# A change to a kernel

A Trainium2 kernel in Tile for eight cores. Each change is traced through the code before it is run; then its result is given, and at the end why.

## The inputs

From the reference program:

~~~python
kernel_name = 'mk_rec_standalone_d1_rec_r8_ec5f32'
_drawn_inputs = setup_float32
def setup_float32(seed: int=0):
    np.random.seed(seed)
    _w = jnp.asarray
    def _rec_inputs():
        import jax
        import jax.numpy as jnp
        _rk = jax.random.key(0)
        r_x0 = jax.random.bernoulli(jax.random.fold_in(_rk, 1), 1e-05, (1024, 12500)).astype(jnp.float32)
        r_x1 = jax.random.bernoulli(jax.random.fold_in(_rk, 2), 2e-05, (1024, 6250)).astype(jnp.float32)
        r_x2 = jax.random.bernoulli(jax.random.fold_in(_rk, 3), 5e-05, (1024, 2500)).astype(jnp.float32)
        r_x3 = jax.random.bernoulli(jax.random.fold_in(_rk, 4), 0.0001, (1024, 1250)).astype(jnp.float32)
        r_x4 = jax.random.bernoulli(jax.random.fold_in(_rk, 5), 0.0002, (1024, 625)).astype(jnp.float32)
        r_x5 = jax.random.bernoulli(jax.random.fold_in(_rk, 6), 0.0005, (1024, 250)).astype(jnp.float32)
        r_x6 = jax.random.bernoulli(jax.random.fold_in(_rk, 7), 0.001, (1024, 1000)).astype(jnp.float32)
        r_x7 = jax.random.bernoulli(jax.random.fold_in(_rk, 8), 0.002, (1024, 500)).astype(jnp.float32)
        r_x8 = jax.random.bernoulli(jax.random.fold_in(_rk, 9), 0.005, (1024, 200)).astype(jnp.float32)
        r_x9 = jax.random.bernoulli(jax.random.fold_in(_rk, 10), 0.01, (1024, 100)).astype(jnp.float32)
        return (r_x0, r_x1, r_x2, r_x3, r_x4, r_x5, r_x6, r_x7, r_x8, r_x9)
    r_x0, r_x1, r_x2, r_x3, r_x4, r_x5, r_x6, r_x7, r_x8, r_x9 = _rec_inputs()
    def _L0_rec_setup():
        import jax, jax.numpy as jnp
        import numpy as np
        VOCABS = [12500, 6250, 2500, 1250, 625, 250, 1000, 500, 200, 100]
        BATCH = 1024
        EMB_DIM = 64
        key = jax.random.key(0)
        inp = {}
        for i, v in enumerate(VOCABS):
            key, k_idx, k_w = jax.random.split(key, 3)
            idx = jax.random.randint(k_idx, (BATCH,), 0, v)
            inp[f'x{i}'] = jax.nn.one_hot(idx, v, dtype=jnp.float32)
            inp[f'w{i}'] = jax.random.normal(k_w, (v, EMB_DIM), dtype=jnp.float32) * 0.05
        return inp
    _L0_rec_all = _L0_rec_setup()
    _L0_rec_in = {k: v for k, v in _L0_rec_all.items() if k in ('w0', 'w1', 'w2', 'w3', 'w4', 'w5', 'w6', 'w7', 'w8', 'w9')}
    del _L0_rec_all
    return {'r_x0': r_x0, 'r_x1': r_x1, 'r_x2': r_x2, 'r_x3': r_x3, 'r_x4': r_x4, 'r_x5': r_x5, 'r_x6': r_x6, 'r_x7': r_x7, 'r_x8': r_x8, 'r_x9': r_x9, 'L0_rec_w0': _L0_rec_in['w0'], 'L0_rec_w1': _L0_rec_in['w1'], 'L0_rec_w2': _L0_rec_in['w2'], 'L0_rec_w3': _L0_rec_in['w3'], 'L0_rec_w4': _L0_rec_in['w4'], 'L0_rec_w5': _L0_rec_in['w5'], 'L0_rec_w6': _L0_rec_in['w6'], 'L0_rec_w7': _L0_rec_in['w7'], 'L0_rec_w8': _L0_rec_in['w8'], 'L0_rec_w9': _L0_rec_in['w9']}
def setup_float32(seed=0):
    import zlib
    import numpy as np
    out = dict(_drawn_inputs(seed))
    spreads = {}
    factors = {}
    for name, (base, spread) in spreads.items():
        noise = np.random.default_rng([zlib.crc32(name.encode()), seed]).standard_normal(out[name].shape)
        drawn = base * np.exp(spread * noise) if base else spread * noise
        out[name] = jnp.asarray(drawn.astype(out[name].dtype))
    for name, factor in factors.items():
        out[name] = (out[name] * factor).astype(out[name].dtype)
    return out
def setup_inputs():
    return {k: jnp.asarray(v).astype(jnp.bfloat16) for k, v in setup_float32(0).items()}
~~~

## The kernel

This version passes the check below.

~~~python
import math
import numpy as np
from concourse import bass, mybir
from concourse.libnrt import PhysicalAddress, get_dma_mask_from_physical, logical_to_physical_core_id
BF = mybir.dt.bfloat16
F32 = mybir.dt.float32
U32 = mybir.dt.uint32
ET = mybir.EngineType
ACTF = mybir.ActivationFunctionType
ALU = mybir.AluOpType
V = [12500, 6250, 2500, 1250, 625, 250, 1000, 500, 200, 100]
NH = 8
XW = 896
NXT = 4
NPS = 3
ROLE = [0, 6, 7, 1, 2, 3, 4, 5]
STAGED = (6, 7)
FIRST = {6: (0, 1, 4, 5), 7: (0, 4, 5)}
THEN = {6: (7, 6, 2, 3), 7: (1, 2, 3, "7a", "6a", 7, 6)}
EARLY = {6: 64, 7: 192}
FROM = {6: (192, 512), 7: (192 + 64, 192 + 256)}
APART = (2, 3, 6, 7)
MINE = {6: {7: range(1, 5), 6: (0, 5, 6)}, 7: {"7a": range(1, 4), "6a": (0,), 7: (4,), 6: (5, 6)}}
END = 1000
def input_shard_spec():
    return {}
class Part:
    def __init__(self, table, off, g0, starts, width, lo=0, hi=None):
        self.t, self.off, self.g0, self.starts, self.width = table, off, g0, starts, width
        self.lo, self.hi = lo, hi
def plan(role):
    if role == 0:
        segs = [(0, 5), (320, 5), (640, 1)]
        parts = [(0, 0, 0, [9940 + 640 * g for g in range(4)], 640), (9, 640, 0, [0, 25, 50, 75], 25)]
    elif role <= 5:
        segs = [(512, 5), (0, 4), (256, 4)]
        base, wd, t = {1: (0, 828, 0), 2: (3312, 828, 0), 3: (6624, 829, 0), 4: (0, 782, 1), 5: (3122, 782, 1)}[role]
        parts = [(t, 0, 0, [base + wd * g for g in range(4)], wd)]
    elif role == 6:
        segs = [(0, 5), (320, 5), (640, 4)]
        parts = [
            (2, 0, 0, [0, 625, 1250, 1875], 625),
            (7, 640, 0, [0, 244], 256),
            (8, 640, 2, [0], 256),
        ]
    else:
        segs = [(0, 5), (320, 5), (640, 4)]
        parts = [
            (3, 0, 0, [0, 310, 620, 930], 320),
            (4, 320, 0, [0, 310], 320),
            (5, 320, 2, [0], 256),
            (6, 640, 0, [0, 248, 496, 744], 256),
        ]
    return segs, parts
SLOTS = {
    0: [(9, [(2, 0, 128)]), (0, [(0, 0, 128), (1, 0, 128)])],
    6: [(2, [(0, 0, 128), (1, 0, 128)]), (7, [(2, 0, 64)]), (8, [(2, 64, 32)])],
    7: [(3, [(0, 0, 128)]), (4, [(1, 0, 64)]), (5, [(1, 64, 32)]), (6, [(2, 0, 128)])],
}
ROWS = {7: 252}
SENDS = {6: [(0, 1, 192), (1, 2, 512)], 7: [(0, 4, 256)]}
def x_loads(role, h):
    segs, parts = plan(role)
    out = []
    for t, off, g0, starts, wd in parts:
        stride = starts[1] - starts[0] if len(starts) > 1 else 0
        groups = [(g0, starts, wd)]
        if h == NH - 1 and starts[-1] + wd > V[t]:
            groups = [(g0, starts[:-1], wd)] if len(starts) > 1 else []
            groups.append((g0 + len(starts) - 1, starts[-1:], V[t] - starts[-1]))
        for gg, ss, ww in groups:
            mine = [i for i, (c, n) in enumerate(segs) if c < off + ww and off < c + 64 * n]
            cuts = [[i] for i in mine]
            if role == 6 and 0 < h < 3:
                cuts = [mine]
            for cut in cuts:
                a = max(off, segs[cut[0]][0])
                c, n = segs[cut[-1]]
                b = min(off + ww, c + 64 * n)
                out.append((cut, t, a, gg, len(ss), stride, ss[0] + a - off, b - a))
    return out
def x_pads(role, h):
    segs, _ = plan(role)
    width = max(c + 64 * n for c, n in segs)
    holes = []
    for g in range(4):
        cov = sorted((a, a + wd) for _, _, a, gg, ng, _, _, wd in x_loads(role, h) if gg <= g < gg + ng)
        at = 0
        for a, b in cov + [(width, width)]:
            if a > at:
                holes.append([g, 1, at, a])
            at = max(at, b)
    if {(a, b) for _, _, a, b in holes} and all((0, 1) and sum(1 for q in holes if q[2:] == p[2:]) == 4 for p in holes):
        return [[0, 4, a, b] for a, b in sorted({(a, b) for _, _, a, b in holes})]
    return holes
def w_plan(role):
    segs, parts = plan(role)
    loads, zeroed, masks = [], set(), {}
    for t, off, g0, starts, wd in parts:
        for si, (c, n) in enumerate(segs):
            if not (c < off + wd and off < c + 64 * n):
                continue
            run, lo = 2 * n, c - off
            d = starts[1] - starts[0] if len(starts) > 1 else 0
            cut = ROWS.get(t, wd)
            full = [g for g, s in enumerate(starts) if s + lo + 32 * run <= V[t] and (g or cut == wd)]
            if len(starts) < 4 or len(full) < len(starts):
                zeroed.add(si)
            if full:
                loads.append((si, 32 * (g0 + full[0]), 32 * len(full), t, starts[full[0]] + lo, d, len(full), run))
            for g in range(len(starts)):
                if g in full:
                    continue
                first = starts[g] + lo
                rows = min(V[t] - first, cut - lo)
                p = 32 * (g0 + g)
                if rows >= run:
                    loads.append((si, p, rows // run, t, first, 0, 1, run))
                if rows % run:
                    loads.append((si, p + rows // run, 1, t, first + rows // run * run, 0, 1, rows % run))
            for g in range(1, len(starts)):
                dup = max(0, min(starts[g - 1] + (wd if g > 1 else cut), V[t]) - starts[g] - lo)
                assert dup % run == 0
                if dup:
                    masks.setdefault(si, []).append((32 * (g0 + g), dup // run))
    return loads, zeroed, masks
def phys_of(logical, node):
    return PhysicalAddress.from_phys(logical_to_physical_core_id(logical, node, trn_type="TRN2"), node_id=node)
class Track:
    def __init__(self, engines, sems):
        self.e, self.s = engines, sems
        self.n = {k: 0 for k in engines}
        self.seen = {k: {} for k in engines}
        self.wr, self.rd = {}, {}
    def wait(self, eng, token, **kw):
        sem, val, name = token
        if self.seen[eng].get(name, 0) < val:
            self.e[eng].wait_ge(sem, val, **kw)
            self.seen[eng][name] = val
    def mark(self, key, token):
        self.wr.setdefault(key, []).append(token)
    def need(self, eng, reads, writes, strict=False):
        toks = []
        for k in reads:
            toks += self.wr.get(k, [])
        for k in writes:
            toks += [t for t in self.wr.get(k, []) + self.rd.get(k, []) if strict or t[2] != eng]
        best = {}
        for t in toks:
            if t[2] == eng == "pe":
                continue
            if t[1] > best.get(t[2], (None, 0, None))[1]:
                best[t[2]] = t
        for t in best.values():
            self.wait(eng, t)
    def op(self, eng, fn, reads=(), writes=(), more=False):
        self.need(eng, reads, writes)
        inst = fn()
        self.n[eng] += 1
        inst.then_inc(self.s[eng], 1)
        tok = (self.s[eng], self.n[eng], eng)
        for k in writes:
            if more:
                self.wr.setdefault(k, []).append(tok)
            else:
                self.wr[k] = [tok]
                self.rd[k] = []
        for k in reads:
            self.rd.setdefault(k, []).append(tok)
        return tok
    def close(self):
        for k, e in self.e.items():
            left = END - self.n[k]
            assert left > 0
            e.drain().then_inc(self.s[k], left)
def kernel(tc, ins, outs):
    nc = tc.nc
    xs = [ins[f"r_x{i}"] for i in range(10)]
    ws = [ins[f"L0_rec_w{i}"] for i in range(10)]
    out = outs[0]
    eye_dram = nc.inline_tensor(np.eye(128).astype(mybir.dt.np(BF)), name="eyes")
    def dram(t, offset, pattern):
        return bass.AP(t.tensor if hasattr(t, "tensor") else t, offset, pattern)
    import contextlib
    with contextlib.ExitStack() as st:
        pool = st.enter_context(tc.sbuf_pool(name="sb", bufs=1))
        pps = st.enter_context(tc.psum_pool(name="pps", bufs=1))
        x = [pool.tile([128, 4 * XW], BF, name=f"x{h}") for h in range(NH)]
        w = pool.tile([128, 14 * 128], BF, name="w")
        wm = pool.tile([128, 3 * 640], BF, name="wm")
        msk = pool.tile([128, 4], F32, name="msk")
        mskh = pool.tile([128, 4], F32, name="mskh")
        dummy = pool.tile([128, 256], BF, name="dummy")
        w2 = pool.tile([128, 14 * 128], BF, name="wsq")
        xt = [pool.tile([128, 14 * 128], F32, name=f"xt{i}") for i in range(NXT)]
        x2 = [pool.tile([128, 14 * 256], BF, name=f"xsq{i}") for i in range(NXT)]
        eye = pool.tile([128, 128], BF, name="eye")
        raw = [pool.tile([128, 384], BF, name=f"raw{b}") for b in range(NH)]
        stg = [pool.tile([128, 896], BF, name=f"stg{b}") for b in range(NH)]
        ot = [pool.tile([128, 704], BF, name=f"ot{b}") for b in range(NH)]
        pt = pool.tile([128, 1152], F32, name="pt")
        fin = pool.tile([128, 128], BF, name="fin")
        tq = [pool.tile([128, 192], F32, name=f"tq{i}") for i in range(NH)]
        ps = [pps.tile([128, 1024], F32, name=f"ps{i}") for i in range(NPS)]
        red = pps.tile([128, 1024], F32, name="red")
        E = {"sp": nc.sync, "act": nc.scalar, "pool": nc.gpsimd, "dve": nc.vector, "pe": nc.tensor}
        S = {k: tc.alloc_semaphore(f"s_{k}", fresh=True) for k in E}
        sx = {(h, s): tc.alloc_semaphore(f"sx{h}_{s}", fresh=True) for h in range(NH) for s in range(3)}
        sw = [tc.alloc_semaphore(f"sw{s}", fresh=True) for s in range(3)]
        swp = [tc.alloc_semaphore(f"swp{s}", fresh=True) for s in range(3)]
        se = tc.alloc_semaphore("se", fresh=True)
        ssend = tc.alloc_semaphore("ssend", fresh=True)
        srecv = [tc.alloc_semaphore(f"srecv{b}", fresh=True) for b in range(NH)]
        srecl = {(b, r): tc.alloc_semaphore(f"srecl{b}_{r}", fresh=True) for b in STAGED for r in THEN[b] if isinstance(r, int) and r < 6}
        srece = {(b, r): tc.alloc_semaphore(f"srece{b}_{r}", fresh=True) for b in STAGED for r in SENDS}
        sreca = {r: tc.alloc_semaphore(f"sreca{r}", fresh=True) for r in SENDS}
        srecq = {r: tc.alloc_semaphore(f"srecq{r}", fresh=True) for r in APART}
        everything = [t[:] for t in [*x, w, wm, msk, mskh, dummy, w2, *xt, *x2, eye, *raw, *stg, *tq, *ps, red]]
        done = {(S[k], END): list(everything) for k in E}
        with tc.tile_critical(name="all", done=done):
            for arm in nc.switch_core_id(engines=list(E.values()), n=256):
                rank = arm.logical % 8
                role = ROLE[rank]
                T = Track(E, S)
                segs, _ = plan(role)
                ns = len(segs)
                j0s = [sum(n for _, n in segs[:i]) for i in range(ns)]
                slots = SLOTS.get(role, [(None, [(i, 0, 128) for i in range(ns)])])
                nsl = len(slots)
                masked = {}
                for i, (_, chunks) in enumerate(slots):
                    if chunks[0][2] < 128:
                        masked[i] = 640 * len(masked)
                loads, zeroed, masks = w_plan(role)
                wcount = [[0, 0, 0], [0, 0, 0]]
                def wcols(si, rows):
                    a = j0s[si] * 128
                    return slice(a, a + rows * 64)
                for si in sorted(zeroed):
                    sl = wcols(si, 2 * segs[si][1])
                    T.op("pool", lambda: nc.gpsimd.memset(w[:, sl].bitcast(U32), 0), writes=[("w", si)])
                def load_w(l, eng):
                    si, p0, np_, t, row, d, ng, rows = l
                    T.need(eng, [], [("w", si)] if si in zeroed else [], strict=True)
                    T.e[eng].dma_start(
                        out=w[p0 : p0 + np_, wcols(si, rows)],
                        in_=dram(ws[t], row * 64, [[d * 64, ng], [rows * 64, np_ // ng], [1, rows * 64]]),
                    ).then_inc((swp if eng == "pool" else sw)[si], 16)
                    wcount[eng == "pool"][si] += 16
                split = (len(loads) + 2) // 2 if role >= 6 else 2 if role == 0 else len(loads)
                for l in loads[:split]:
                    load_w(l, "act")
                ahead = 4
                def pad(h, eng):
                    for g, ng, a, b in x_pads(role, h):
                        p0, np_ = 32 * g, 32 * ng
                        if a % 2:
                            v = x[h][:].rearrange("p (k c) -> p k c", k=4)[p0 : p0 + np_, :, a : a + 1]
                            T.op(eng, lambda: T.e[eng].memset(v, 0.0), writes=[("xp", h)], more=True)
                            a += 1
                        if b > a:
                            v = x[h][:].bitcast(U32).rearrange("p (k c) -> p k c", k=4)[p0 : p0 + np_, :, a // 2 : b // 2]
                            T.op(eng, lambda: T.e[eng].memset(v, 0), writes=[("xp", h)], more=True)
                order = []
                def load_x(h):
                    T.need("sp", [("xp", h)], [])
                    x3 = x[h][:].rearrange("p (k c) -> p k c", k=4)
                    loads_h = x_loads(role, h)
                    for first in sorted({cut[0] for cut, *_ in loads_h}):
                        if len(order) >= ahead:
                            T.wait("sp", order[-ahead])
                        sem, name, n = sx[h, first], f"sx{h}_{first}", 0
                        for cut, t, a, g0, ng, d, c, wd in loads_h:
                            if cut[0] == first:
                                nc.sync.dma_start(
                                    out=x3[32 * g0 : 32 * (g0 + ng), :, a : a + wd],
                                    in_=dram(xs[t], h * 128 * V[t] + c, [[d, ng], [V[t], 128], [1, wd]]),
                                ).then_inc(sem, 16)
                                n += 16
                                segs_here = cut
                        order.append((sem, n, name))
                        for s in segs_here:
                            T.wr[("x", h, s)] = [order[-1]] + T.wr.get(("xp", h), [])
                T.op("dve", lambda: nc.vector.memset(dummy[:].bitcast(U32), 0), writes=["dummy"])
                def warm():
                    for i in range(15):
                        m = nc.tensor.matmul(red[:, 0:256], lhsT=dummy[:, 0:128], rhs=dummy[:], start=True, stop=True)
                    return m
                T.op("pe", warm, reads=["dummy"], writes=["r0"])
                pad(0, "dve")
                pad(1, "dve")
                if masks:
                    T.op("dve", lambda: nc.vector.memset(msk[:], 1.0), writes=["msk"])
                    T.op("dve", lambda: nc.vector.memset(mskh[:], math.sqrt(0.5)), writes=["msk"], more=True)
                    T.need("dve", ["msk"], [])
                    for si, drops in masks.items():
                        for p0, np_ in drops:
                            for m in (msk, mskh):
                                T.op("dve", lambda: nc.vector.memset(m[p0 : p0 + np_, si : si + 1], 0.0), writes=["msk"], more=True)
                if masked:
                    T.op("pool", lambda: nc.gpsimd.memset(wm[:].bitcast(U32), 0), writes=["wm"])
                    T.wait("pool", (S["pool"], T.n["pool"], "pool"))
                for h in range(NH):
                    if h > 1:
                        pad(h, "pool" if role >= 6 and h % 2 == 0 else "dve")
                    load_x(h)
                    if h == 3 and rank == 0:
                        nc.sync.dma_start(out=eye[:], in_=eye_dram[:, :]).then_inc(se, 16)
                        T.wr["eye"] = [(se, 16, "se")]
                    if h == 0:
                        for l in loads[split:]:
                            load_w(l, "pool")
                if role >= 6:
                    T.wait("pool", (S["pool"], T.n["pool"], "pool"))
                for si in range(ns):
                    T.wr[("w", si)] = [(sw[si], wcount[0][si], f"sw{si}"), (swp[si], wcount[1][si], f"swp{si}")]
                if role == 5:
                    T.op("dve", lambda: nc.vector.memset(w[0:1, wcols(1, 6)], 0.0), writes=[("w", 1)], more=True)
                for si in range(ns):
                    sl = wcols(si, 2 * segs[si][1])
                    m = dict(scale=mskh[:, si : si + 1] if si in masks else math.sqrt(0.5))
                    T.op("act", lambda: nc.scalar.activation(out=w2[:, sl], in_=w[:, sl], func=ACTF.Square, **m), reads=[("w", si), "msk"], writes=[("w2", si)])
                def mask_mul(o, si, p0, np_):
                    i = w[p0 : p0 + np_, wcols(si, 2 * segs[si][1])]
                    if si in masks:
                        return nc.vector.tensor_scalar(out=o, in0=i, scalar1=msk[p0 : p0 + np_, si : si + 1], scalar2=None, op0=ALU.mult)
                    return nc.vector.tensor_copy(out=o, in_=i)
                shared = {slots[i][1][0][0] for i in masked}
                def mask_weights(s):
                    if s in masks and s not in shared:
                        T.op("dve", lambda: mask_mul(w[:, wcols(s, 2 * segs[s][1])], s, 0, 128), reads=[("w2", s), "msk"], writes=[("w", s)], more=True)
                    for i, at in masked.items():
                        if slots[i][1][0][0] != s:
                            continue
                        ((_, p0, np_),) = slots[i][1]
                        n = 128 * segs[s][1]
                        o = wm[p0 : p0 + np_, at : at + n]
                        T.op("dve", lambda: mask_mul(o, s, p0, np_), reads=[("w", s), "msk"], writes=["wm"], more=True)
                def transpose(h, s, ja=0, jb=None):
                    c, n = segs[s]
                    jb = n if jb is None else jb
                    src = x[h][:].bitcast(F32).rearrange("p (k c) -> p k c", k=4)[:, :, c // 2 : c // 2 + 32 * n]
                    src = src.rearrange("p k (r j) -> p j k r", r=32)[:, ja:jb]
                    dst = xt[h % NXT][:, (j0s[s] + ja) * 128 : (j0s[s] + jb) * 128]
                    dst = dst.rearrange("p (j r k) -> p j k r", k=4, r=32)
                    T.op("dve", lambda: nc.vector.transpose(out=dst, in_=src), reads=[("x", h, s)], writes=[("xt", h % NXT, s), ("xt", h % NXT, s, ja)], more=ja > 0)
                def square(h, s, eng, a, b):
                    if b <= a:
                        return
                    js = range(j0s[s] + a, j0s[s] + b)
                    from_segs = [i for i in range(ns) if j0s[i] < js[-1] + 1 and js[0] < j0s[i] + segs[i][1]]
                    o = x2[h % NXT][:, js[0] * 256 : js[-1] * 256 + 256]
                    i = xt[h % NXT][:].bitcast(BF)[:, js[0] * 256 : js[-1] * 256 + 256]
                    fn = {
                        "act": lambda: nc.scalar.activation(out=o, in_=i, func=ACTF.Square),
                        "dve": lambda: nc.vector.tensor_tensor(out=o, in0=i, in1=i, op=ALU.mult),
                        "pool": lambda: nc.gpsimd.tensor_tensor(out=o, in0=i, in1=i, op=ALU.mult),
                    }[eng]
                    T.op(eng, fn, reads=[("xt", h % NXT, i) for i in from_segs], writes=[("x2", h % NXT, j) for j in js])
                def view(t, s):
                    return t.rearrange("p (j r two) -> p j r two", two=2, r=128)
                started = {}
                def sums_at(h, s):
                    return (h + (role >= 6 and h == NH - 1 and s == 2)) % NPS
                def products(h, which, cuts=None):
                    xv = view(xt[h % NXT][:].bitcast(BF), 0)
                    for s in which:
                        q = sums_at(h, s)
                        p = ps[q]
                        for i, (_, pieces) in enumerate(slots):
                            if s not in [k[0] for k in pieces]:
                                continue
                            o = p[:, 512 - 64 * (nsl - i) : 512 - 64 * (nsl - i) + 64]
                            total = sum(2 * segs[q][1] for q, _, _ in pieces)
                            for ja, jb in cuts or [(0, segs[s][1])]:
                                def go():
                                    at = started.get((h, i), 0)
                                    for j in range(j0s[s] + ja, j0s[s] + jb):
                                        for par in range(2):
                                            c = (j - j0s[s] if i in masked else j) * 128 + par * 64
                                            m = nc.tensor.matmul(
                                                o,
                                                lhsT=xv[:, j, :, par],
                                                rhs=wm[:, masked[i] + c : masked[i] + c + 64] if i in masked else w[:, c : c + 64],
                                                start=at == 0,
                                                stop=at == total - 1,
                                            )
                                            at += 1
                                    started[h, i] = at
                                    return m
                                T.op(
                                    "pe", go,
                                    reads=[("xt", h % NXT, s, ja) if cuts else ("xt", h % NXT, s), "wm" if i in masked else ("w", s)],
                                    writes=[("ps", q)], more=any(k[0] == h for k in started),
                                )
                counted = {}
                def squares(h, order, whole=True):
                    p = ps[h % NPS]
                    xv = view(x2[h % NXT][:], 0)
                    total = sum(2 * n for _, n in segs)
                    at = counted.get(h, 0)
                    for s, a, b in order:
                        if b <= a:
                            continue
                        js = range(j0s[s] + a, j0s[s] + b)
                        def go():
                            nonlocal at
                            for j in js:
                                for par in range(2):
                                    m = nc.tensor.matmul(
                                        p[:, 512:576],
                                        lhsT=xv[:, j, :, par],
                                        rhs=w2[:, j * 128 + par * 64 : j * 128 + par * 64 + 64],
                                        start=at == 0,
                                        stop=at == total - 1,
                                    )
                                    at += 1
                            return m
                        T.op(
                            "pe", go,
                            reads=[("x2", h % NXT, j) for j in js] + [("w2", s)],
                            writes=[("psq", h % NPS)], more=at > 0,
                        )
                    counted[h] = at
                    assert (at == total) == whole
                def copy_early(h):
                    n, a = 64 * (nsl + 1), EARLY[role]
                    T.op("act", lambda: nc.scalar.activation(out=raw[h][:, 0:a], in_=ps[h % NPS][:, 576 - n : 576 - n + a], func=ACTF.Copy), reads=[("ps", h % NPS)], writes=[("rawe", h)])
                def finish_step(h):
                    n = 64 * (nsl + 1)
                    src = ps[h % NPS][:, 576 - n : 576]
                    if rank == 0:
                        T.op("act", lambda: nc.scalar.activation(out=ot[h][:, 640:704], in_=src[:, 0:64], func=ACTF.Copy), reads=[("ps", h % NPS)], writes=[("o9", h)])
                        T.op("act", lambda: nc.scalar.activation(out=stg[h][:, 0:128], in_=src[:, 64:192], func=ACTF.Copy), reads=[("ps", h % NPS), ("psq", h % NPS)], writes=[("stg", h)])
                    elif role in APART and h == NH - 1:
                        a, k = EARLY.get(role, 0), sums_at(h, 2)
                        T.op("dve", lambda: nc.vector.tensor_copy(out=raw[h][:, a : n - 64], in_=ps[k][:, 576 - n + a : 512]), reads=[("ps", k)], writes=[("raw", h)])
                        T.op("act", lambda: nc.scalar.activation(out=raw[h][:, n - 64 : n], in_=src[:, n - 64 : n], func=ACTF.Copy), reads=[("psq", h % NPS)], writes=[("rawq", h)])
                    else:
                        T.op("act", lambda: nc.scalar.activation(out=raw[h][:, 0:n], in_=src, func=ACTF.Copy), reads=[("ps", h % NPS), ("psq", h % NPS)], writes=[("raw", h)])
                root = phys_of(arm.logical - rank, arm.node_id_4)
                def mask_from(phys):
                    return get_dma_mask_from_physical(phys % 128, root.phys)
                def ndma(r):
                    return bin(mask_from(phys_of(arm.logical - rank + r, arm.node_id_4).phys)).count("1")
                nsent = 0
                def send(h):
                    mask = mask_from(int(arm))
                    def go(o, i, sem):
                        nonlocal nsent
                        nc.gpsimd.remote_dma(o, i, sem, ssend, root.pnc, root.rid, mask)
                        nsent += bin(mask).count("1")
                    if role in APART and h == NH - 1:
                        if role < 6:
                            a, q = 0, role * 128 + 64
                            late = [(stg[h][:, role * 128 : role * 128 + 64], raw[h][:, 0:64], srecl[h, role])]
                        else:
                            a, q = EARLY[role], 768 + 64 * (role - 6)
                            col, to = FROM[role]
                            T.need("pool", [("rawe", h)], [])
                            go(ot[h][:, col : col + a], raw[h][:, 0:a], sreca[role])
                            n = 64 * nsl - a
                            late = [(ot[h][:, to : to + n], raw[h][:, a : a + n], srece[h, role])]
                        T.need("pool", [("raw", h)], [])
                        for l in late:
                            go(*l)
                        T.need("pool", [("rawq", h)], [])
                        go(stg[h][:, q : q + 64], raw[h][:, 64 * nsl : 64 * nsl + 64], srecq[role])
                        return
                    T.need("pool", [("raw", h)], [])
                    if role < 6:
                        go(stg[h][:, role * 128 : role * 128 + 128], raw[h][:, 0:128], srecl.get((h, role), srecv[h]))
                    else:
                        sem = srece.get((h, role), srecv[h])
                        for s0, n, col in SENDS[role]:
                            go(ot[h][:, col : col + 64 * n], raw[h][:, 64 * s0 : 64 * (s0 + n)], sem)
                        q = 768 + 64 * (role - 6)
                        go(stg[h][:, q : q + 64], raw[h][:, 64 * nsl : 64 * nsl + 64], sem)
                def add(o, srcs, start, stop):
                    for i, m in enumerate(srcs):
                        r = nc.tensor.matmul(o, lhsT=eye[:], rhs=m, start=start and i == 0, stop=stop and i == len(srcs) - 1)
                    return r
                def arrived(sem, total, tiles):
                    nc.tensor.wait_ge(sem, total, synchronizes=[nc.tensor.lower_ap(t) for t in tiles])
                def parts_of(b):
                    sg, o = stg[b], ot[b]
                    tab = [o[:, 192 + 64 * i : 256 + 64 * i] for i in range(8)]
                    both = [sg[:, 128 * r : 128 * r + 128] for r in range(6)]
                    return tab, both, [sg[:, 768:832], sg[:, 832:896]]
                def bank(b):
                    i = (0, 1, 0, None, 1)[b]
                    return red[:, 512 * i : 512 * i + 384], [f"r{i}"], f"r{i}"
                def reduce_block(b):
                    R, before, key = bank(b)
                    tab, both, qs = parts_of(b)
                    T.need("pe", [("stg", b), ("o9", b), "eye"], before)
                    arrived(srecv[b], sum(ndma(r) * (1 + len(SENDS.get(ROLE[r], []))) for r in range(1, 8)), [stg[b][:], ot[b][:]])
                    def sums():
                        add(R[:, 0:128], both[:4], True, True)
                        add(R[:, 128:256], both[4:], True, True)
                        add(R[:, 256:320], tab, True, True)
                        return add(R[:, 320:384], qs, True, True)
                    T.op("pe", sums, writes=[key])
                def reduce_sums(b):
                    R, _, key = bank(b)
                    R = R.rearrange("p (c e) -> p c e", c=3)
                    t, o = tq[b], ot[b]
                    T.op("dve", lambda: nc.vector.tensor_reduce(out=t[:, 0:128], in_=R.rearrange("p c e -> p e c"), op=ALU.add, axis=mybir.AxisListType.X), reads=[key], writes=[("tq", b)])
                def reduce_copies(b):
                    R, _, key = bank(b)
                    R = R.rearrange("p (c e) -> p c e", c=3)
                    t, o = tq[b], ot[b]
                    T.op("act", lambda: nc.scalar.activation(out=t[:, 128:192], in_=t[:, 0:64], func=ACTF.Square, scale=math.sqrt(0.5)), reads=[("tq", b)], writes=[("tq2", b)])
                    e = T.op("act", lambda: nc.scalar.activation(out=o[:, 64:192].rearrange("p (c e) -> p c e", c=2), in_=R[:, 0:2, 0:64], func=ACTF.Copy), reads=[key, ("tq", b)], writes=[("oe", b)])
                    done.setdefault((S["act"], e[1]), []).append(ot[b][:])
                def reduce_last(b, eng):
                    t = tq[b]
                    f = T.op(eng, lambda: T.e[eng].tensor_tensor(
                        out=ot[b][:, 0:64], in0=t[:, 128:192], in1=t[:, 64:128], op=ALU.subtract,
                    ), reads=[("tq2", b), ("tq", b)], writes=[("of", b)])
                    done.setdefault((S[eng], f[1]), []).append(ot[b][:])
                def part_bank(b):
                    return (ps[2][:, 0:192], ps[2][:, 512:704], red[:, 512:704])[b - 3]
                def four(b):
                    c = 384 * (b - 3)
                    return pt[:, c : c + 384]
                def reduce_part(b):
                    tab, both, qs = parts_of(b)
                    R = part_bank(b)
                    T.need("pe", [("stg", b), ("o9", b), "eye"], ["r1"] if b == 5 else [("ps", 2), ("psq", 2)])
                    arrived(srecv[b], sum(ndma(r) * (1 + len(SENDS.get(ROLE[r], []))) for r in range(1, 8)), [stg[b][:], ot[b][:]])
                    def sums():
                        add(R[:, 0:128], both[4:], True, False)
                        add(R[:, 64:128], qs, False, False)
                        last = add(R[:, 0:64], tab, False, True)
                        if b == 3:
                            last = add(R[:, 128:192], [m[:, 0:64] for m in both[4:]], True, True)
                        return last
                    T.op("pe", sums, writes=[("part", b)])
                def reduce_four(b, eng):
                    sg = stg[b]
                    T.need(eng, [("stg", b)], [])
                    T.e[eng].wait_ge(srecv[b], sum(ndma(r) * (1 + len(SENDS.get(ROLE[r], []))) for r in range(1, 8)), synchronizes=[T.e[eng].lower_ap(sg[:])])
                    T.op(eng, lambda: T.e[eng].tensor_tensor(out=four(b)[:, 0:256], in0=sg[:, 0:256], in1=sg[:, 256:512], op=ALU.add), writes=[("p0", b)])
                def reduce_second(b):
                    sg, o = stg[b], ot[b]
                    T.need("pool", [("stg", b)], [])
                    T.e["pool"].wait_ge(srecv[b], sum(ndma(r) * (1 + len(SENDS.get(ROLE[r], []))) for r in range(1, 8)), synchronizes=[T.e["pool"].lower_ap(sg[:])])
                    e = T.op("pool", lambda: nc.gpsimd.tensor_tensor(out=o[:, 128:192], in0=sg[:, 512:576], in1=sg[:, 640:704], op=ALU.add), writes=[("oe", b, 128)])
                    done.setdefault((S["pool"], e[1]), []).append(o[:])
                def reduce_two(b, eng):
                    T.op(eng, lambda: T.e[eng].tensor_tensor(out=four(b)[:, 256:384], in0=four(b)[:, 0:128], in1=four(b)[:, 128:256], op=ALU.add), reads=[("p0", b)], writes=[("p3", b)])
                def reduce_four_sums(b):
                    T.op("dve", lambda: nc.vector.tensor_tensor(out=tq[b][:, 0:128], in0=four(b)[:, 256:384], in1=part_bank(b)[:, 0:128], op=ALU.add), reads=[("p3", b), ("part", b)], writes=[("tq", b)])
                def reduce_four_copies(b):
                    t, o = tq[b], ot[b]
                    T.op("act", lambda: nc.scalar.activation(out=t[:, 128:192], in_=t[:, 0:64], func=ACTF.Square, scale=math.sqrt(0.5)), reads=[("tq", b)], writes=[("tq2", b)])
                    for c, src, key in ((64, four(b)[:, 256:320], ("p3", b)), (128, part_bank(b)[:, 128:192], ("part", b)))[: 2 if b == 3 else 1]:
                        e = T.op("act", lambda: nc.scalar.activation(out=o[:, c : c + 64], in_=src, func=ACTF.Copy), reads=[key, ("tq", b)], writes=[("oe", b, c)])
                    done.setdefault((S["act"], e[1]), []).append(o[:])
                def reduce_staged(b):
                    tab, both, qs = parts_of(b)
                    own = [m[:, 0:64] for m in both]
                    t, o = tq[b], ot[b]
                    early = FIRST[b]
                    sums, qsum, e0, before = {
                        6: (ps[0][:, 0:64], ps[0][:, 512:576], red[:, 0:64], [("ps", 0), ("psq", 0), "r0"]),
                        7: (red[:, 512:576], ps[1][:, 512:576], ps[1][:, 0:64], ["r1", ("part", 5), ("ps", 1), ("psq", 1)]),
                    }[b]
                    T.need("pe", [("stg", b), ("o9", b), "eye"], before)
                    arrived(srecv[b], sum(ndma(r) for r in range(1, 8) if ROLE[r] in early), [stg[b][:]])
                    T.e["pool"].wait_ge(srecv[b], sum(ndma(r) for r in range(1, 8) if ROLE[r] in early), synchronizes=[T.e["pool"].lower_ap(stg[b][:])])
                    e = T.op("pool", lambda: nc.gpsimd.tensor_tensor(out=o[:, 128:192], in0=own[4], in1=own[5], op=ALU.add), writes=[("oe1", b)])
                    done.setdefault((S["pool"], e[1]), []).append(o[:])
                    def first():
                        add(e0, [own[r] for r in early if r < 4], True, False)
                        add(qsum, [both[r][:, 64:128] for r in early], True, False)
                        return add(sums, [own[r] for r in early] + [tab[7]], True, False)
                    T.op("pe", first, writes=[("sums", b), ("qsum", b)])
                    held = []
                    for role_ in THEN[b]:
                        last = role_ == THEN[b][-1]
                        if role_ in MINE[b]:
                            of = int(str(role_)[0])
                            sem = srece[b, of] if role_ == of else sreca[of]
                            count = 1 if b == NH - 1 else len(SENDS[of]) + 1
                            arrived(sem, ndma(ROLE.index(of)) * count, [o[:], stg[b][:]])
                            mine = [tab[i] for i in MINE[b][role_]]
                            m = T.op("pe", lambda: add(sums, mine, False, last), writes=[("sums", b)], more=True)
                            done.setdefault((S["pe"], m[1]), []).append(o[:])
                        else:
                            arrived(srecl[b, role_], ndma(ROLE.index(role_)), [stg[b][:]])
                            T.op("pe", lambda: add(sums, [own[role_]], False, last), writes=[("sums", b)], more=True)
                            held.append(role_)
                        if last:
                            T.op("act", lambda: nc.scalar.activation(out=t[:, 128:192], in_=sums, func=ACTF.Square, scale=math.sqrt(0.5)), reads=[("sums", b)], writes=[("tq2", b)])
                        if role_ == 1 or role_ == 3 and b < NH - 1:
                            T.op("pe", lambda: add(e0, [own[r] for r in held], False, role_ == 3), writes=[("es", b)], more=True)
                            T.op("pe", lambda: add(qsum, [both[r][:, 64:128] for r in held], False, False), writes=[("qsum", b)], more=True)
                            held.clear()
                    if held:
                        T.op("pe", lambda: add(e0, [own[r] for r in held], False, True), writes=[("es", b)], more=True)
                    dst = fin if b == NH - 1 else o
                    if b == NH - 1:
                        e = T.op("act", lambda: nc.scalar.activation(out=dst[:, 64:128], in_=e0, func=ACTF.Copy), reads=[("es", b)], writes=[("oe", b)])
                    else:
                        e = T.op("act", lambda: nc.scalar.activation(out=o[:, 64:128], in_=e0, func=ACTF.Copy), reads=[("es", b)], writes=[("oe", b)])
                    done.setdefault((S["act"], e[1]), []).append(dst[:])
                    if b == NH - 1:
                        for r, m in [*((r, both[r][:, 64:128]) for r in held), (7, qs[1])]:
                            arrived(srecq[r], ndma(ROLE.index(r)), [stg[b][:]])
                            add(qsum, [m], False, False)
                        arrived(srecq[6], ndma(ROLE.index(6)), [stg[b][:]])
                        qs = qs[:1]
                    T.op("pe", lambda: add(qsum, qs, False, True), writes=[("qsum", b)], more=True)
                    f = T.op("dve", lambda: nc.vector.tensor_tensor(out=dst[:, 0:64], in0=t[:, 128:192], in1=qsum, op=ALU.subtract), reads=[("qsum", b), ("tq2", b)], writes=[("of", b)])
                    done.setdefault((S["dve"], f[1]), []).append(dst[:])
                def prepare(h, s):
                    transpose(h, s)
                    if h == 0:
                        mask_weights(s)
                N = [n for _, n in segs]
                cut, more = 4, 1 if role >= 6 else 0
                runs = {}
                for h in range(NH - 1):
                    prepare(h, 0)
                    square(h, 0, "pool", 0, cut)
                    if rank and h == 2:
                        send(0)
                    prepare(h, 1)
                    square(h, 1, "act", more, N[1])
                    soon = h == NH - 2 and role >= 6
                    if soon:
                        squares(h - 1, runs[h - 1][:-1], False)
                    products(h, [0])
                    if h:
                        squares(h - 1, runs[h - 1][-1:] if soon else runs[h - 1])
                        finish_step(h - 1)
                        if rank and h > 1 and not soon:
                            send(h - 1)
                    runs[h] = [(0, 0, cut), (1, more, N[1]), (0, cut, N[0] + more), (2, 0, N[2])]
                    if soon:
                        runs[h] = [(0, cut, N[0] + more), (1, more, N[1]), (0, 0, cut), (2, 0, N[2])]
                    products(h, [1])
                    prepare(h, 2)
                    if soon:
                        square(h, 2, "pool", 0, 1)
                        send(h - 1)
                    square(h, 0, "dve", cut, N[0] + more)
                    half = 2 if h == NH - 2 and role else 0
                    if role < 6:
                        square(h, 2, "dve", 0, half)
                    square(h, 2, "act", half, N[2])
                    products(h, [2])
                    if rank == 0:
                        if h >= 6:
                            reduce_last(h - 6, "dve")
                        if h >= 5:
                            reduce_sums(h - 5)
                            reduce_copies(h - 5)
                        if h >= 4:
                            reduce_block(h - 4)
                h = NH - 1
                for s in range(3):
                    if s == 2 and role >= 6:
                        transpose(h, s, 0, 2)
                        transpose(h, s, 2, 4)
                        continue
                    prepare(h, s)
                    if s == 0 and role >= 6:
                        square(h - 1, 2, "dve", 1, 2)
                if role == 0:
                    square(h, 0, "pool", 0, 2)
                    square(h, 0, "act", 2, 5)
                    square(h, 1, "dve", 0, 2)
                    square(h, 2, "dve", 0, 1)
                    reduce_part(3)
                    products(h, [0])
                    squares(h - 1, runs[h - 1])
                    products(h, [1])
                    square(h, 1, "act", 2, 5)
                    finish_step(h - 1)
                    products(h, [2])
                    reduce_last(h - 6, "dve")
                    reduce_sums(h - 5)
                    reduce_copies(h - 5)
                    reduce_four(3, "pool")
                    reduce_two(3, "pool")
                    reduce_four(5, "pool")
                    reduce_two(5, "pool")
                    reduce_second(4)
                    reduce_second(5)
                    reduce_four(4, "dve")
                    squares(h, [(0, 2, 5), (0, 0, 2), (1, 0, 2), (2, 0, 1), (1, 2, 5)])
                    reduce_last(2, "dve")
                    reduce_four_sums(3)
                    finish_step(h)
                    reduce_two(4, "dve")
                    reduce_four_copies(3)
                    reduce_part(4)
                    reduce_part(5)
                    reduce_four_sums(4)
                    reduce_last(3, "dve")
                    reduce_four_sums(5)
                    reduce_four_copies(4)
                    reduce_last(4, "dve")
                    reduce_four_copies(5)
                    reduce_last(5, "dve")
                    reduce_staged(6)
                    reduce_staged(7)
                elif role < 6:
                    square(h, 0, "pool", 0, 2)
                    square(h, 0, "act", 2, 5)
                    square(h, 1, "pool", 0, 1)
                    square(h, 1, "dve", 1, 2)
                    square(h, 2, "dve", 0, 3)
                    squares(h - 1, runs[h - 1])
                    products(h, [0])
                    products(h, [1])
                    square(h, 1, "act", 2, 4)
                    finish_step(h - 1)
                    send(h - 1)
                    square(h, 2, "act", 3, 4)
                    squares(h, [(0, 2, 5), (0, 0, 2)], False)
                    products(h, [2])
                    squares(h, [(1, 2, 4), (1, 1, 2), (1, 0, 1), (2, 3, 4), (2, 0, 3)])
                    finish_step(h)
                    send(h)
                else:
                    square(h, 0, "pool", 0, 1)
                    square(h, 0, "act", 2, 5)
                    square(h, 0, "act", 1, 2)
                    square(h, 1, "pool", 0, 1)
                    square(h, 1, "dve", 2, 3)
                    square(h, 2, "dve", 0, 3)
                    squares(h - 1, runs[h - 1][:-1], False)
                    products(h, [0])
                    squares(h - 1, runs[h - 1][-1:])
                    finish_step(h - 1)
                    send(h - 1)
                    square(h, 1, "pool", 1, 2)
                    squares(h, [(0, 0, 1), (0, 2, 5)], False)
                    products(h, [1])
                    square(h, 1, "act", 3, 5)
                    square(h, 2, "act", 3, 4)
                    copy_early(h)
                    squares(h, [(0, 1, 2)], False)
                    products(h, [2], [(0, 2), (2, 4)])
                    squares(h, [(1, 2, 3), (1, 3, 5), (1, 0, 1), (2, 3, 4), (2, 0, 3), (1, 1, 2)])
                    finish_step(h)
                    send(h)
                if rank:
                    nc.gpsimd.wait_ge(ssend, nsent)
                T.close()
        for arm in tc.SwitchCoreId([ET.SP], n=256):
            if arm.logical % 8 == 0:
                for b, c, src in [*((b, 0, ot[b][:]) for b in range(NH - 1)), (NH - 1, 128, ot[NH - 1][:, 128:704]), (NH - 1, 0, fin[:])]:
                    nc.sync.dma_start(out=dram(out, 128 * b * 704 + c, [[704, 128], [1, src.shape[-1]]]), in_=src)
~~~

## The check

Each version is built for the chip and then run in the instruction-level simulator with its race detector on. The run must end, and the outputs must be finite and agree with the reference within bounds. A version can fail by a data race, a semaphore race, a deadlock, NaN or inf, wrong values, a read of memory that it has not written, or a refusal by the build. The simulator fills memory that was never written with NaN and refuses most reads of bytes that still belong to an earlier tile. Tile gives a tile its slot at its first write; tiles of one tag take their slots in the order in which the code first writes them, while other ready work may be reordered; a deadlock over slots is found when the kernel is built.

## Change 1, to the kernel above

~~~diff
--- before.py
+++ after.py
@@ -572,8 +572,16 @@
                     T.e["pool"].wait_ge(srecv[b], sum(ndma(r) for r in range(1, 8) if ROLE[r] in early), synchronizes=[T.e["pool"].lower_ap(stg[b][:])])
                     e = T.op("pool", lambda: nc.gpsimd.tensor_tensor(out=o[:, 128:192], in0=own[4], in1=own[5], op=ALU.add), writes=[("oe1", b)])
                     done.setdefault((S["pool"], e[1]), []).append(o[:])
+                    if b == NH - 1:
+                        parts = (t[:, 0:64], own[0], own[1]), (t[:, 64:128], own[2], own[3]), (fin[:, 64:128], t[:, 0:64], t[:, 64:128])
+                        for i, (to, x0, x1) in enumerate(parts):
+                            for r in ((1,), (2, 3), ())[i]:
+                                T.e["pool"].wait_ge(srecl[b, r], ndma(ROLE.index(r)), synchronizes=[T.e["pool"].lower_ap(stg[b][:])])
+                            e = T.op("pool", lambda: nc.gpsimd.tensor_tensor(out=to, in0=x0, in1=x1, op=ALU.add), reads=[("e0", b, 0), ("e0", b, 1)] if i == 2 else [("stg", b)], writes=[("e0", b, i)])
+                        done.setdefault((S["pool"], e[1]), []).append(fin[:])
                     def first():
-                        add(e0, [own[r] for r in early if r < 4], True, False)
+                        if b < NH - 1:
+                            add(e0, [own[r] for r in early if r < 4], True, False)
                         add(qsum, [both[r][:, 64:128] for r in early], True, False)
                         return add(sums, [own[r] for r in early] + [tab[7]], True, False)
                     T.op("pe", first, writes=[("sums", b), ("qsum", b)])
@@ -595,17 +603,14 @@
                         if last:
                             T.op("act", lambda: nc.scalar.activation(out=t[:, 128:192], in_=sums, func=ACTF.Square, scale=math.sqrt(0.5)), reads=[("sums", b)], writes=[("tq2", b)])
                         if role_ == 1 or role_ == 3 and b < NH - 1:
-                            T.op("pe", lambda: add(e0, [own[r] for r in held], False, role_ == 3), writes=[("es", b)], more=True)
+                            if b < NH - 1:
+                                T.op("pe", lambda: add(e0, [own[r] for r in held], False, role_ == 3), writes=[("es", b)], more=True)
                             T.op("pe", lambda: add(qsum, [both[r][:, 64:128] for r in held], False, False), writes=[("qsum", b)], more=True)
                             held.clear()
-                    if held:
-                        T.op("pe", lambda: add(e0, [own[r] for r in held], False, True), writes=[("es", b)], more=True)
                     dst = fin if b == NH - 1 else o
-                    if b == NH - 1:
-                        e = T.op("act", lambda: nc.scalar.activation(out=dst[:, 64:128], in_=e0, func=ACTF.Copy), reads=[("es", b)], writes=[("oe", b)])
-                    else:
+                    if b < NH - 1:
                         e = T.op("act", lambda: nc.scalar.activation(out=o[:, 64:128], in_=e0, func=ACTF.Copy), reads=[("es", b)], writes=[("oe", b)])
-                    done.setdefault((S["act"], e[1]), []).append(dst[:])
+                        done.setdefault((S["act"], e[1]), []).append(dst[:])
                     if b == NH - 1:
                         for r, m in [*((r, both[r][:, 64:128]) for r in held), (7, qs[1])]:
                             arrived(srecq[r], ndma(ROLE.index(r)), [stg[b][:]])
~~~

### Trace

1. The hunks in order.
 - Hunk 1a: for `b == 7` on rank 0, three new `nc.gpsimd.tensor_tensor` adds write `tq[7][:, 0:64]`, `tq[7][:, 64:128]` and `fin[:, 64:128]`. Pool waits on `srecl[7,1]`, `srecl[7,2]` and `srecl[7,3]` are added, with a `done` entry for `fin` on `S["pool"]`.
 - Hunk 1b: `first()` skips the `e0` matmuls (`ps[1][:, 0:64]`) when `b == 7`.
 - Hunk 2a: the `e0` add at `role_ == 1` is skipped for `b == 7`.
 - Hunk 2b: the block `if held:` that adds into `e0` is removed.
 - Hunk 2c: the ScalarE copy of `e0` into `fin[:, 64:128]` is removed, and the act `done` line moves under `if b < NH - 1`.

2. Values for hunk 1a. `own[r]` is `stg[7][:, 128r : 128r+64]`. The old `e0` for block 7 summed early roles below 4, which is (0), then role 1, then `held` = [2, 3], so it was own 0+1+2+3. The new adds form t0 = own0+own1, t1 = own2+own3 and fin = t0+t1. These are the same four terms, held in fp32 in `tq` and rounded once to bf16 in `fin`. The sum agrees with the old one up to fp32 association.

3. Who writes each source, and does Pool wait for it?
 - own[0] comes from `finish_step(7)` on rank 0, `stg[h][:, 0:128]` with key `("stg", 7)`. The first add lists `reads=[("stg", b)]`, so `T.need("pool", ...)` waits for the act token.
 - own[1] is sent by role 1. Role 1 is not in `APART`, so it sends 128 columns with `srecl.get((7, 1))`. The wait on `srecl[7,1]` precedes the i=0 add.
 - own[2] and own[3] come from roles 2 and 3, which are in `APART`. Their `late` entry sends `raw[h][:, 0:64]` to `stg[h][:, role*128 : role*128+64]` with `srecl[h, role]`. Both waits precede the i=1 add.

 The keys exist, because `THEN[7]` holds integers 1, 2 and 3 below 6. Each wait has the value `ndma(ROLE.index(r))`, one transfer, which is the PE's own value for that semaphore. Every source is ordered before its read.

4. Could two waiters on one `srecl` be a semaphore race? Each of the three has one sender and one transfer, and the only visible operations on the receiver are `wait_ge`. PE and Pool both wait for the full value, and no clear or second increment is printed. No different increment can meet either wait.

5. Could a transfer still in flight overlap the Pool's reads? Roles 2 and 3 send their square columns later, to `stg[7][:, role*128+64 : role*128+128]`, under `srecq`. Pool reads only the 64 columns below those. Role 6 and 7 squares land at 768 to 896. The bytes are disjoint.

6. Pool to Pool through SBUF: the third add reads what the first two wrote. The Trainium skill's GPSIMD page says consecutive Pool instructions are no barrier between cores. Here `reads=[("e0", b, 0), ("e0", b, 1)]` finds tokens named "pool". `need` drops same-engine tokens only where `t[2] == eng == "pe"` for reads, so a `wait_ge` on `S["pool"]` for the later count is issued. For `("e0", b, i)` at i = 0, 1, 2 the keys are distinct, so neither token is overwritten. The reads of `t` come after completion.

7. Does anything else touch these bytes?
 - `tq[7]` is [128, 192] fp32. In block 7 only ScalarE's square writes `t[:, 128:192]`, and the DVE subtraction reads that part. `reduce_sums`, `reduce_four_sums` and `reduce_four_copies` are called for blocks 1 to 5 only. Columns 0:128 are Pool's alone.
 - `fin[:, 0:64]` is written by DVE and `fin[:, 64:128]` by Pool, which are separate bytes.

8. Operand legality. All three adds have SBUF operands: bf16 inputs with fp32 output twice, then fp32 inputs with bf16 output. No PSUM operand reaches GpSimd, which the Trainium skill's PSUM page forbids. Shapes are [128, 64] throughout. Conversion bf16 to fp32 on this engine already occurs in `reduce_four(3, "pool")`. The fp32-to-bf16 write is a two-input elementwise add, with no accumulator output. No printed rule refuses it.

9. Could the new Pool waits close a cycle? On rank 0, Pool's work after them is only the drain in `T.close`, since `reduce_staged(7)` is the last call. The awaited transfers come from other cores, which never wait on rank 0 in the printed lines. The act token for `("stg", 7)` belongs to `finish_step(7)`, issued earlier on ScalarE. Nothing PE, ScalarE or DVE does in block 7 waits for the new Pool tokens. No cycle exists.

10. Hunks 1b and 2a on PSUM. Dropping `e0` leaves `qsum` in `ps[1][:, 512:576]` and `sums` in `red[:, 512:576]`. `first()` still begins each with `start=True`, each in its own 2 KiB bank. At `role_ == 1` the `qsum` add of `both[1][:, 64:128]` remains and `held.clear()` still runs. Can the removed matmuls leave a group unstarted? Nothing now writes or reads `ps[1][:, 0:64]` in block 7, so no half-open group is left there.

11. Hunk 2b for block 6. `THEN[6]` = (7, 6, 2, 3). Role 2 fills `held`; role 3 appends and then meets `role_ == 3 and b < NH - 1`, so `e0` gets its `stop=True` add and `held` clears. The removed block never ran for 6. For block 7, `held` stays [2, 3] after the loop and still feeds the `srecq` loop into `qsum`. Both paths keep their terms.

12. Hunk 2c and the final store. The copy of `fin` to DRAM needs both halves complete. `done` now names `fin` under `(S["pool"], e[1])`, with `e` left by the i=2 add, and under `(S["dve"], f[1])`. The earlier `done` for `ot[7]`, using the `e` of the own[4]+own[5] add, is recorded before `e` is rebound. For block 6 the act line still runs with `dst = o`. No half is left uncovered.

13. Weighing. No fault followed from any hunk. The riskiest new access is the Pool's third add reading `tq[7]` straight after two Pool writes, closed by the `("e0", b, 0)` and `("e0", b, 1)` reads that make `need` wait. Next is own[0], closed by `reads=[("stg", b)]`. The residual doubt is a builder rule about the mixed-dtype add. The forecast is a pass.

Verdict before the run: it passes the check (chance of passing: 93 in 100).

### Result

The version passed the check.

## Why change 1 passed

A near version failed with a data race:

~~~text
concourse.bass_interp.WorkerRaceCondition: Worker process crashed during simulation: 1 (exit code 1)
Worker 1 raised bass_rust.RaceCondition: Single-core race (core 0)
READ(stg7_138) without proper synchronization with prior op WRITE(stg7_138) which is Activation instruction #43, but this READ is only synchronized with Activation instructions through #32.
Prior Instruction I-4003 : ACT Activation wait:S[s_pe]>=62 out=[dt.bfloat16@stg7_138_set:[[896, 128], [1, 128]]] in=[dt.float32@ps1_158_set+448:[[1024, 128], [1, 128]], 0, 1, 0] func=ActivationFunctionType.Copy  update:S[s_act]++1 layer=timed_kernel
[cut]
~~~

From that version to this one:

~~~diff
--- before.py
+++ after.py
@@ -578,5 +578,5 @@
                             for r in ((1,), (2, 3), ())[i]:
                                 T.e["pool"].wait_ge(srecl[b, r], ndma(ROLE.index(r)), synchronizes=[T.e["pool"].lower_ap(stg[b][:])])
-                            e = T.op("pool", lambda: nc.gpsimd.tensor_tensor(out=to, in0=x0, in1=x1, op=ALU.add), reads=[("e0", b, j) for j in range(i) if i == 2], writes=[("e0", b, i)])
+                            e = T.op("pool", lambda: nc.gpsimd.tensor_tensor(out=to, in0=x0, in1=x1, op=ALU.add), reads=[("e0", b, 0), ("e0", b, 1)] if i == 2 else [("stg", b)], writes=[("e0", b, i)])
                         done.setdefault((S["pool"], e[1]), []).append(fin[:])
                     def first():
~~~

The weakest place is own[0], `stg[7][:, 0:64]`. It is the only operand of the new Pool adds that rank 0's own ScalarE writes, in `finish_step(h)`. The `srecl` waits cover only own[1], own[2] and own[3]. In this version `else [("stg", b)]` makes `T.need` find the act token and issue a Pool wait on `S["act"]` before the first add.

The near version had `reads=[("e0", b, j) for j in range(i) if i == 2]`, which is empty for i = 0 and 1. Its message fits this, though the printed part does not name the reading engine: a READ of `stg7_138` against Activation #43, a Copy writing [128, 128] from `ps1_158`, with the reader synchronized only through Activation #32 (likely the `stg[5]` write, awaited in Pool's block-5 adds).

In the kernel before the change, PE read own[0] after `T.need("pe", [("stg", b), ("o9", b), "eye"], before)`. A wait on PE alone gives Pool nothing.

The third add stays ordered by `("e0", b, 0), ("e0", b, 1)`, since `need` drops same-engine read tokens only for "pe". The deciding rule comes from the code and the message: each engine must itself be synchronized with the writer.

The trace in hindsight. Step 3 decided it: it found that `reads=[("stg", b)]` makes Pool wait for the act write of own[0], the line the near version lacked. Step 7 has a false count: "are called for blocks 1 to 5 only". `reduce_sums(h - 5)` runs for h = 5, 6 and then 7, so blocks 0, 1 and 2 are reduced there, and `reduce_four_sums` handles 3, 4 and 5; the calls span blocks 0 to 5. Block 7 is still excluded, so the finding there stands. Step 13's doubt about the mixed-dtype add is settled for the build and simulator; a chip was not run.

To carry over. When sums move from one engine to another, check for each operand that the new engine is itself synchronized with its writer, including operands written locally that no receive semaphore covers.
